# A change to a kernel

A Trainium2 kernel in raw Bass. Each change is traced through the code before it is run; then its result is given, and at the end why.

## The inputs

From the reference program:

~~~python
kernel_name = 'mk_flamingo_gated_d1_seqx_r4_55e778'
~~~

The reference program's inputs, by name, type and shape:

~~~text
x: float32 [4, 512, 512]
itok_BxS_13_99985: int32 [4, 512]
ctx_2048: float32 [4, 512, 512]
g_xattn: float32 [1]
g_ffn: float32 [1]
L0_ffn_gate_w: float32 [1408, 512]
L0_ffn_up_w: float32 [1408, 512]
L0_ffn_down_w: float32 [512, 1408]
L0_ffn_gate_s: float32 [1408]
L0_ffn_up_s: float32 [1408]
L0_ffn_down_s: float32 [512]
~~~

## The kernel

This version passes the check below. Parts that the changes do not touch are left out, as marked.

~~~python
from contextlib import ExitStack
import concourse.bass as bass
from concourse import mybir
from concourse.bass import ds
F32 = mybir.dt.float32
F32R = mybir.dt.float32r
FP16 = mybir.dt.float16
I32 = mybir.dt.int32
U32 = mybir.dt.uint32
ALU = mybir.AluOpType
ACT = mybir.ActivationFunctionType
AX = mybir.AxisListType.X
P = 128
TOKENS = 2048
D = 512
KC = D // P
EXPERTS = 4
VOCAB = 25000
PER_EXPERT = VOCAB // EXPERTS
TILES = TOKENS // P
STEPS = TILES + EXPERTS - 1
CT = TOKENS // P
INTER = 1408
IC = INTER // P
BLOCK = 4
BLOCKS = TILES // BLOCK
PIECE = INTER // 2
# ... lines 28 to 36 stand in the diff
LO_BITS = (1 << 12) - 1
PASSES = [(0, 0), (1, 0), (0, 1)]
CTX_WORDS = EXPERTS * KC * 2 * D
XBUF_WORDS = BLOCK * 2 * D
PREP_AT = {5: 0, 6: 1, 7: 2, 8: 3}
def ring_slot(k):
    return (k + 4) % RING
def row_slot(b, t):
    return (RING + BLOCK * b + t) % ROWS
def down_slot(c):
# ... lines 47 to 52 stand in the diff
    x1_v = scratch[0:TOKENS, :].rearrange("(t p) h -> p t h", p=P)
    with ExitStack() as ctx:
        def sb(name, shape, dt):
            return ctx.enter_context(nc.sbuf_tensor(name, shape, dt))
        def psum(name):
            return ctx.enter_context(nc.psum_tensor(name, [P, D], F32))
        def sem(name):
            return ctx.enter_context(nc.semaphore(name))
# ... lines 61 to 71 left out
        ident = sb("ident", [P, P], F32)
# ... lines 73 to 81 left out
        gg = sb("gg", [P, 2], F32)
        tg = sb("tg", [P, 2], F32)
        gidx = sb("gidx", [P, STEPS], U32)
        sidx = sb("sidx", [P, STEPS], U32)
# ... lines 86 to 91 stand in the diff
        checked = nc.alloc_sbuf_tensor_at("checked", [P, 2, D], I32, offset=spare)
        junk = nc.alloc_sbuf_tensor_at("junk", [P, PIECE], F32, offset=spare + 2 * D * 4)
        low_bits = tmp[:, :].bitcast(I32)
        wgu_bytes = 2 * KC * 2 * INTER * 4
        ctx_in_bytes = EXPERTS * KC * D * 4
        ctx_in = nc.alloc_sbuf_tensor_at("ctx_in", [P, EXPERTS, KC, D], F32,
                                         offset=wgu_base + wgu_bytes - ctx_in_bytes)
        route_at = [wgu_base + 3 * 2 * INTER * 4]
        def rt(name, shape, dt):
            count = 1
            for n in shape[1:]:
                count *= n
            at = route_at[0]
            route_at[0] = (at + count * (2 if dt == FP16 else 4) + 31) // 32 * 32
# ... lines 106 to 144 stand in the diff
        packed = rt("packed", [1, 2], I32)
        bank = [psum(f"bank{n}") for n in range(8)]
        z_ps, y_ps, g_ps, u_ps = bank[0], bank[1], bank[0], bank[1]
# ... lines 148 to 155 left out
        def xbuf(b):
            base = CTX_WORDS - XBUF_WORDS * (b % 2)
            return work[:, ds(base, XBUF_WORDS)]
        def xpart(b, u, s):
            base = CTX_WORDS - XBUF_WORDS * (b % 2)
            return work[:, ds(base + (2 * u + s) * D, D)]
        def hpart(s, last=False):
            if last:
                return hp[0][:, s, :]
            return work[:, CTX_WORDS + (2 + s) * D:CTX_WORDS + (3 + s) * D]
        def ctx_w(e, c, s):
            return work[:, ds(e * (KC * 2 * D) + (c * 2 + s) * D, D)]
        def down_w(c, s):
            return work[:, (c * 2 + s) * D:(c * 2 + s + 1) * D]
        names = """ids_in small_in consts route_pe route_sb route_step tables_ready
            piece_landed piece_hi piece_lo down_hi down_lo x_landed stored rows_a rows_b
            bn_parts bn_mv var_ready rstd_ready xn_ready xt_done xhi_ready xlo_ready
# ... lines 173 to 203 stand in the diff
                sp.dma_start(raw[:, ds(at, 1), :], gu_v[:, ds(row, 1), ds(half_, 1), :])\
                  .then_inc(S["piece_landed"], 16)
            for q in range(RAWS):
                if q:
                    sp.wait_ge(S["piece_landed"], 16 * q)
                piece(q % RAWS, q // 2, q % 2)
            def check_row(c):
                sp.dma_start(checked[:, ds(c % 2, 1), :], dw_v[ds(c, 1)].bitcast(I32)
                             .rearrange("c p h -> p c h")).then_inc(S["check_landed"], 16)
            check_row(0)
            sp.wait_ge(S["check_landed"], 16)
            check_row(1)
            def next_piece(q):
                *at, split, all_before = piece_at(q)
                sp.wait_ge(S["piece_landed"], all_before)
                hold(sp)
# ... lines 220 to 235 stand in the diff
                    at = row_slot(b, 2 * half_)
                    sp.dma_start(rows[:, at:at + 2, :], x1_v[:, t:t + 2, :]).then_inc(landed, 16)
                    if b == 0 and half_ == 0:
                        sp.wait_ge(S["stored"], 16 * 16)
            sp.wait_ge(S["stored"], 16 * (BLOCK + EXPERTS - 1))
# ... lines 241 to 247 left out
            sp.wait_ge(S["down_lo"], IC)
            load_rows(1)
            for b in range(2, BLOCKS):
                sp.wait_ge(S["out_stored"], 16 * BLOCK * (b - 1))
                load_rows(b)
            sp.wait_ge(S["out_stored"], 16 * BLOCK * (BLOCKS - 1))
            for t in range(BLOCK):
# ... lines 255 to 284 stand in the diff
                    .then_inc(S["stored"], 16)
            def inverse_std(m):
                pool.wait_ge(S["var_ready"], m + 1)
                pool.tensor_tensor(rstd[:, 0:1], ve[:, 0:1], half[:, :], ALU.pow)\
                    .then_inc(S["rstd_ready"], 1)
            def first_inverse_std(t):
# ... lines 291 to 325 stand in the diff
                    pool.wait_ge(S["index_now"], 2 * (k - 1))
                    hold(pool)
# ... lines 328 to 331 left out
            for k in range(14, STEPS + 1):
                if k + 2 < STEPS:
                    inverse_std(k + 2)
                elif k < STEPS:
# ... lines 336 to 347 stand in the diff
                        inverse_std(STEPS + BLOCK * (b + 1) + t)
                for u in range(BLOCK):
# ... lines 350 to 359 left out
                        rows[:, row_slot(b, t), :], None).then_inc(done, 16)
        @block.scalar
# ... lines 362 to 373 stand in the diff
            def h_hi(k, last=False):
                act.wait_ge(S["ht_done"], k + 1)
                act.activation(hpart(0, last), ht_ps[:, :], ACT.Copy).then_inc(S["hhi_ready"], 1)
            def silu(k):
                act.wait_ge(S["z_done"], k + 1)
                act.activation(sh[:, :], z_ps[:, :], ACT.Silu).then_inc(S["silu_ready"], 1)
            def piece_hi(q):
                act.wait_ge(S["piece_landed"], 16 * (q + 1))
                act.activation(wgu[:, ds(q // 2, 1), 0, ds(q % 2 * PIECE, PIECE)],
                               raw[:, ds(q % RAWS, 1), :], ACT.Copy).then_inc(S["piece_hi"], 1)
            def piece_sum(q):
# ... lines 385 to 393 stand in the diff
                silu(k)
                x_hi(k + 1, 0, 0)
# ... lines 396 to 434 left out
        def _(dve):
            steps = [0]
            def then(ins):
# ... lines 438 to 523 stand in the diff
                hold(dve)
                dve.bn_aggr(mv[:, 0, :], bn[:, 0, :]).then_inc(S["bn_mv"], 1)
# ... lines 526 to 543 left out
            def first_norm(t):
# ... lines 545 to 548 left out
                dve.tensor_scalar((tmp, xn)[t % 2][:, :], rows[:, row_slot(0, t), :],
                                  mv[:, 1 + t, 0:1], rstd[:, 1 + t:2 + t],
                                  ALU.subtract, ALU.mult).then_inc(S["xn_ready"], 1)
            def x_lo(m, b, u, turned=xt_ps):
                dve.wait_ge(S["xhi_ready"], m + 1)
# ... lines 554 to 560 stand in the diff
            def h_lo(k, last=False):
                dve.wait_ge(S["hhi_ready"], k + 1)
                dve.tensor_tensor(hpart(1, last), ht_ps[:, :], hpart(0, last).bitcast(F32), ALU.subtract)\
                   .then_inc(S["hlo_ready"], 1)
            def update(k):
                at = ring_slot(k)
                dve.wait_ge(S["y_done"], k + 1)
                dve.scalar_tensor_tensor(out=rows[:, ds(at, 1), :], in0=y_ps[:, :].unsqueeze(1),
                                         scalar=tg[:, 0:1], in1=rows[:, ds(at, 1), :],
                                         op0=ALU.mult, op1=ALU.add).then_inc(S["rows_ready"], 1)
            def piece_lo(q):
                dve.wait_ge(S["piece_hi"], q + 1)
                at = ds(q % 2 * PIECE, PIECE)
                dve.tensor_tensor(wgu[:, ds(q // 2, 1), 1, at], raw[:, ds(q % RAWS, 1), :],
                                  wgu[:, ds(q // 2, 1), 0, at].bitcast(F32), ALU.subtract)\
# ... lines 576 to 582 stand in the diff
                   .then_inc(S["bits_done"], 1)
            def step(k):
                h_lo(k - 1)
                norm(k + 1, ring_slot(k + 1))
                landed(k + 2)
                stats(k + 2, ring_slot(k + 2))
                piece_lo(k - 1)
# ... lines 590 to 627 stand in the diff
            first_stats(0)
            hidden(17)
# ... lines 630 to 633 left out
            dve.wait_ge(S["sums_done"], PIECES)
# ... lines 635 to 692 left out
            def add(b, u):
                at = row_slot(b, (u + 2) % BLOCK)
# ... lines 695 to 728 left out
                mlp_block(b)
            mlp_block(BLOCKS - 1, last=True)
# ... lines 731 to 746 stand in the diff
                pe.wait_ge(S["xn_ready"], STEPS + t + 1)
                for c in range(KC):
                    mm = pe.transpose(bank[2 + t][:, c * P:(c + 1) * P],
                                      (tmp, xn)[t % 2][:, c * P:(c + 1) * P], ident[:, :])
                mm.then_inc(S["xt_done"], 1)
            def turn_x(m):
                pe.wait_ge(S["xn_ready"], m + 1)
                if not isinstance(m, int) or m:
                    pe.wait_ge(S["xlo_ready"], m)
# ... lines 756 to 832 stand in the diff
                second_product(17, 2 if empty else 1, e=e_17)
                first_turn_x(2)
                first_turn_x(3)
# ... lines 836 to 842 stand in the diff
            with pe.If(no_18 > 0):
                last_tiles(empty=True)
            with pe.Else():
                last_tiles(empty=False)
            def inner_product(out_ps, b, row, c, passes):
                last = len(passes) * KC - 1
                for n in range(last + 1):
                    (w, s), h = passes[n // KC], n % KC
                    moving = xbuf(b).rearrange("p (u s h j) -> p s h u j", u=BLOCK, s=2, h=KC)[:, s, h]
                    mm = pe.matmul(out_ps[:, :], wgu[:, row + h, w, c * P:(c + 1) * P], moving,
                                   start=n == 0, stop=n == last)
                return mm
            def down_product(b, c, passes):
                pe.wait_ge(S["hlo_ready"], STEPS + IC * b + c + 1)
                pe.wait_ge(S["down_lo"], c + 1)
                for u in range(BLOCK):
# ... lines 859 to 862 left out
                    for n, (w, s) in enumerate(passes):
                        mm = pe.matmul(acc_ps[u][:, :], hslot(c)[:, s, u * P:(u + 1) * P],
# ... lines 865 to 920 left out
~~~

## The check

Each version is built for the chip and then run in the instruction-level simulator with its race detector on. The run must end, and the outputs must be finite and agree with the reference within bounds. A version can fail by a data race, a semaphore race, a deadlock, NaN or inf, wrong values, a read of memory that it has not written, or a refusal by the build. The simulator fills memory that was never written with NaN and refuses most reads of bytes that still belong to an earlier tile. The race detector takes semaphore waits and drains, with what follows from them, as order. Queue order serves between TensorE's matmuls and transposes, except in the row-tile case below; on another engine it does not order a compute instruction's write after an earlier compute instruction's read, whatever the distance. It also counts as data races, when nothing orders them, two engines on one PSUM bank and 32-partition quadrant, reads included; two matmuls from different row tiles of one tiling mode into one bank and quadrant; and two Pool instructions in which different Q7 cores both read or both write the same 16 partitions, the cores being counted from each operand's start partition. A wait on an engine's compute instruction covers its earlier compute instructions. Most reads of SBUF or PSUM bytes last written under another tensor's name are refused, padding included.

## Change 1, to the kernel above

~~~diff
--- before.py
+++ after.py
@@ -28,9 +28,9 @@
 PIECES = 2 * KC * 2
 RING = 6
 ROWS = 8
-POOL_LO = 5
-POOL_LO_NEXT = 7
-POOL_LO_LATE = 14
+ROUND = 1.5 * 2 ** 30
+CHECK_AT = 6
+FIRST = 2
 PACKED = 15
 RAWS = 4
 EPS = 1e-5
@@ -47,6 +47,7 @@
     return 2 + (c + 3) % 4
 def build(nc, x, ids, ctxT, g_x, g_f, guT, dwT, gate_s, up_s, down_s, out):
     scratch = nc.dram_tensor("x1_rows", [2 * TOKENS + STEPS * P, D], F32).ap()
+    by_rank = nc.dram_tensor("token_by_rank", [TOKENS, 1], U32).ap()
     ctx_v = ctxT.rearrange("e (c p) f -> e p c f", p=P)
     gu_v = guT.rearrange("(r p) (v n) -> p r v n", p=P, v=2)
     dw_v = dwT.rearrange("(c p) h -> c p h", p=P)
@@ -86,6 +87,8 @@
         oidx = sb("oidx", [P, TILES], U32)
         tiles = sb("tiles", [1, 2, STEPS], I32)
         inow = sb("inow", [P, 2], U32)
+        rank_i = sb("rank_i", [P, CT], U32)
+        token_i = sb("token_i", [P, CT], U32)
         hp = [nc.alloc_sbuf_tensor_at(f"hp{n}", [P, 2, D], F32R, offset=at) for n, at in enumerate(
             (raw_base, raw_base + 2 * D * 4, work_base + IC * 2 * D * 4))]
         spare = work_base + (CTX_WORDS + XBUF_WORDS // 2) * 4
@@ -106,39 +109,33 @@
             assert route_at[0] <= wgu_base + wgu_bytes - ctx_in_bytes
             return nc.alloc_sbuf_tensor_at(name, shape, dt, offset=at)
         ids_i = rt("ids_i", [P, CT], I32)
-        ids_f = rt("ids_f", [P, CT], F32)
-        at_least = rt("at_least", [P, EXPERTS + 1, CT], F32)
-        of = rt("of", [P, EXPERTS, CT], F32)
-        ones_f = rt("ones_f", [P, EXPERTS * CT], F32)
-        seen = rt("seen", [P, EXPERTS, CT], F32)
-        here = rt("here", [P, EXPERTS], F32)
-        here16 = rt("here16", [P, EXPERTS], FP16)
-        tri = rt("tri", [P, P], FP16)
+        bound = rt("bound", [P, EXPERTS - 1, CT], I32)
+        at_least = rt("at_least", [P, EXPERTS + 1, CT], FP16)
+        of = rt("of", [P, EXPERTS, CT], FP16)
+        ones_f = rt("ones_f", [P, EXPERTS * CT], FP16)
+        seen = rt("seen", [P, 1 + EXPERTS * CT], FP16)
+        not_before = rt("not_before", [P, P], FP16)
         ones16 = rt("ones16", [P, P], FP16)
-        before = rt("before", [P, 2, EXPERTS], F32)
-        pad_i = rt("pad_i", [P, EXPERTS], I32)
-        pad = rt("pad", [P, EXPERTS], F32)
-        pad_end = rt("pad_end", [P, EXPERTS], F32)
-        end = rt("end", [P, EXPERTS], F32)
-        small = [rt(f"small{n}", [P, EXPERTS], F32) for n in range(6)]
-        pos = [rt(f"pos{n}", [P, EXPERTS, CT], F32) for n in range(3)]
-        slot = rt("slot", [P, CT], F32)
-        shift = rt("shift", [P, CT], F32)
+        count, count_up, rounded, gap = [rt(f"small{n}", [P, EXPERTS], F32) for n in range(4)]
+        pad = rt("pad", [1, EXPERTS], F32)
+        pad_end = rt("pad_end", [1, EXPERTS], F32)
+        own_rank = rt("own_rank", [P, EXPERTS, CT], F32)
         rank = rt("rank", [P, CT], F32)
-        place_i = rt("place_i", [P, 2, CT], I32)
-        low_i = rt("low_i", [P, 2, CT], I32)
-        high_i = rt("high_i", [P, 2, CT], I32)
-        low = rt("low", [P, 2, CT], F32)
-        high = rt("high", [P, 2, CT], F32)
-        iota_p = rt("iota_p", [P, P], F32)
-        token = rt("token", [P, CT], F32)
+        slots = [rt(f"slots{n}", [P, CT], F32) for n in range(EXPERTS - 1)]
+        tile_up = rt("tile_up", [P, CT], F32)
+        minus_low = rt("minus_low", [P, CT], FP16)
+        high = rt("high", [P, CT], FP16)
+        rank_up = rt("rank_up", [P, CT], FP16)
+        token = rt("token", [P, CT], FP16)
+        token_0 = rt("token_0", [P, CT], FP16)
+        minus_j = rt("minus_j", [P, P, CT], FP16)
+        is_low = rt("is_low", [P, P, CT], FP16)
+        tile_of = rt("tile_of", [P, STEPS, CT], FP16)
+        is_high = rt("is_high", [P, STEPS, CT], FP16)
+        in_tile = rt("in_tile", [P, 2, STEPS, CT], FP16)
         dump = rt("dump", [P, STEPS], F32)
+        empty = rt("empty", [P, STEPS], F32)
         tile_at = rt("tile_at", [1, STEPS], F32)
-        is_low = [rt(f"is_low{n}", [P, CT, P], FP16) for n in range(2)]
-        is_high = rt("is_high", [P, CT, 3, STEPS], FP16)
-        is_high2 = rt("is_high2", [P, CT, TILES], FP16)
-        table = rt("table", [P, 3, STEPS], F32)
-        empty = rt("empty", [P, 2, STEPS], F32)
         owner = rt("owner", [1, 4, STEPS], F32)
         shifts = rt("shifts", [1, PACKED], I32)
         shifted = rt("shifted", [1, 2, PACKED], I32)
@@ -173,31 +170,28 @@
             z_done y_done silu_ready h_ready ht_done hhi_ready hlo_ready u_done rows_ready
             scaled gates_ready dsb_ready ctx_hi ctx_lo out_stored index_now held
             check_landed bits_done sums_done loose_step loose_ready loose_counted flag_ready
-            acc_done oidx_ready table_loaded""".split()
+            acc_done oidx_ready table_loaded low_ready first_ready rank_ready ranked bits_clear""".split()
         S = {n: sem(n) for n in names}
+        first_landed = [sem(f"first_landed{k}") for k in range(FIRST)]
         ctx_landed = [sem(f"ctx_landed{e}") for e in range(EXPERTS)]
         down_landed = [sem(f"down_landed{n}") for n in range(4)]
         last_stored = [sem(f"last_stored{t}") for t in range(BLOCK)]
         def hold(eng):
             eng.sem_inc(S["held"])
-        def ctx_lo(eng, n):
-            eng.wait_ge(S["ctx_hi"], n + 1)
-            eng.tensor_tensor(ctx_w(n // KC, n % KC, 1), ctx_in[:, n // KC, n % KC, :],
-                              ctx_w(n // KC, n % KC, 0).bitcast(F32), ALU.subtract)\
-               .then_inc(S["ctx_lo"], 1)
         block = ctx.enter_context(nc.Block())
         @block.sync
         def _(sp):
             sp.dma_start(ids_i[:, :], ids).then_inc(S["ids_in"], 16)
             for e in range(EXPERTS):
                 sp.dma_start(ctx_in[:, e], ctx_v[e]).then_inc(ctx_landed[e], 16)
-            sp.wait_ge(S["x_landed"], 16)
             for s, src in enumerate((gate_s, up_s)):
                 sp.dma_start(gs[:, s, :], src).then_inc(S["small_in"], 16)
             sp.wait_ge(S["table_loaded"], 1)
             for s, src in enumerate((g_x, g_f)):
                 sp.dma_start(gg[:, s:s + 1], src.partition_broadcast(P)).then_inc(S["small_in"], 16)
+            sp.wait_ge(first_landed[FIRST - 1], 16)
             sp.dma_start(dsb[:, :], down_s.partition_broadcast(P)).then_inc(S["small_in"], 16)
+            sp.wait_ge(S["x_landed"], 16)
             def piece_at(q):
                 return sp.snap(q % RAWS), sp.snap(q // 2), sp.snap(q % 2), sp.snap(q - RAWS + 1), sp.snap(16 * q)
             def piece(at, row, half_):
@@ -220,16 +214,26 @@
                 sp.wait_ge(S["piece_lo"], split)
                 hold(sp)
                 piece(*at)
-            with sp.Fori(RAWS, RAWS + IC - 2) as q:
+            checks_from = CHECK_AT + RAWS
+            with sp.Fori(RAWS, checks_from) as q:
                 next_piece(q)
-                c, c_before, c_checked = sp.snap(q - 2), sp.snap(16 * (q - 2)), sp.snap(q - 2)
+            with sp.Fori(checks_from, PIECES) as q:
+                next_piece(q)
+                before_q = CHECK_AT + RAWS - 2
+                c, c_before, c_checked = (sp.snap(q - before_q), sp.snap(16 * (q - before_q)),
+                                          sp.snap(q - before_q))
                 sp.wait_ge(S["check_landed"], c_before)
                 hold(sp)
                 sp.wait_ge(S["bits_done"], c_checked)
                 hold(sp)
                 check_row(c)
-            with sp.Fori(RAWS + IC - 2, PIECES) as q:
-                next_piece(q)
+            for c in range(2 + PIECES - checks_from, IC):
+                sp.wait_ge(S["check_landed"], 16 * c)
+                sp.wait_ge(S["bits_done"], c)
+                check_row(c)
+            sp.wait_ge(S["ranked"], 16 * CT)
+            sp.dma_start(oidx[:, :], by_rank.rearrange("(t p) o -> p (t o)", p=P))\
+              .then_inc(S["oidx_ready"], 16)
             def load_rows(b):
                 for half_, landed in enumerate((S["rows_a"], S["rows_b"])):
                     t = BLOCK * b + 2 * half_
@@ -255,30 +259,44 @@
                 sp.wait_ge(last_stored[t], 16)
         @block.gpsimd
         def _(pool):
+            exact = dict(allow_small_or_imprecise_dtypes=True)
             pool.memset(half[:, :], -0.5).then_inc(S["consts"], 1)
-            pool.memset(ident[:, :], 0.0).then_inc(S["consts"], 1)
+            pool.iota(bound[:, :, :], pattern=[[PER_EXPERT, EXPERTS - 1], [0, CT]], base=PER_EXPERT,
+                      channel_multiplier=0).then_inc(S["consts"], 1)
+            pool.memset(not_before[:, :], -1.0).then_inc(S["consts"], 1)
             pool.memset(ones16[:, :], 1.0).then_inc(S["consts"], 1)
-            pool.wait_ge(S["consts"], 3)
-            pool.affine_select(out=ident[:, :], in_=ident[:, :], compare_op=ALU.not_equal, fill=1.0,
+            pool.wait_ge(S["consts"], 4)
+            pool.affine_select(out=not_before[:, :], in_=not_before[:, :], compare_op=ALU.is_ge, fill=0.0,
                                base=0, pattern=[[-1, P]], channel_multiplier=1).then_inc(S["consts"], 1)
-            pool.affine_select(out=tri[:, :], in_=ones16[:, :], compare_op=ALU.is_gt, fill=0.0,
-                               base=0, pattern=[[1, P]], channel_multiplier=-1).then_inc(S["consts"], 1)
-            exact = dict(allow_small_or_imprecise_dtypes=True)
-            pool.iota(iota_p[:, :], pattern=[[1, P]], base=0, channel_multiplier=0, **exact)\
-                .then_inc(S["consts"], 1)
             pool.iota(token[:, :], pattern=[[1, CT]], base=0, channel_multiplier=CT, **exact)\
                 .then_inc(S["consts"], 1)
-            pool.iota(dump[:, :], pattern=[[P, STEPS]], base=TOKENS, channel_multiplier=1, **exact)\
+            pool.iota(minus_j[:, :, :], pattern=[[-1, P], [0, CT]], base=0, channel_multiplier=0, **exact)\
+                .then_inc(S["consts"], 1)
+            pool.iota(tile_of[:, :, :], pattern=[[P, STEPS], [0, CT]], base=0, channel_multiplier=0, **exact)\
+                .then_inc(S["consts"], 1)
+            pool.iota(dump[:, :], pattern=[[P, STEPS]], base=TOKENS + 1, channel_multiplier=1, **exact)\
                 .then_inc(S["consts"], 1)
             pool.iota(tile_at[:, :], pattern=[[P, STEPS]], base=0, channel_multiplier=0, **exact)\
                 .then_inc(S["consts"], 1)
             pool.iota(shifts[:, :], pattern=[[2, PACKED]], base=0, channel_multiplier=0)\
                 .then_inc(S["consts"], 1)
-            pool.wait_ge(S["consts"], 10)
-            def gather(at, index):
+            pool.iota(token_i[:, :], pattern=[[1, CT]], base=0, channel_multiplier=CT)\
+                .then_inc(S["consts"], 1)
+            pool.memset(ident[:, :], 0.0).then_inc(S["consts"], 1)
+            pool.wait_ge(S["consts"], 13)
+            pool.affine_select(out=ident[:, :], in_=ident[:, :], compare_op=ALU.not_equal, fill=1.0,
+                               base=0, pattern=[[-1, P]], channel_multiplier=1).then_inc(S["consts"], 1)
+            pool.memset(low_bits, 0).then_inc(S["bits_clear"], 1)
+            pool.wait_ge(S["consts"], 14)
+            def gather(at, index, landed=S["x_landed"]):
                 pool.indirect_dma_start(
                     rows[:, at, :], None, x, bass.IndirectOffsetOnAxis(ap=index, axis=0))\
-                    .then_inc(S["x_landed"], 16)
+                    .then_inc(landed, 16)
+            def place_tokens(c_from, c_to):
+                for c in range(c_from, c_to):
+                    pool.indirect_dma_start(
+                        by_rank, bass.IndirectOffsetOnAxis(ap=rank_i[:, c:c + 1], axis=0),
+                        token_i[:, c:c + 1], None).then_inc(S["ranked"], 16)
             def store(at, index):
                 pool.indirect_dma_start(
                     scratch, bass.IndirectOffsetOnAxis(ap=index, axis=0), rows[:, at, :], None)\
@@ -291,35 +309,35 @@
                 pool.wait_ge(S["var_ready"], STEPS + t + 2)
                 pool.tensor_tensor(rstd[:, 1 + t:3 + t], ve[:, 1 + t:3 + t],
                                    half[:, :].to_broadcast([P, 2]), ALU.pow).then_inc(S["rstd_ready"], 2)
-            pool.memset(low_bits, 0).then_inc(S["bits_done"], 1)
-            for n in range(POOL_LO):
-                ctx_lo(pool, n)
+            pool.wait_ge(S["first_ready"], 1)
+            gather(ring_slot(0), gidx[:, 0:1], first_landed[0])
             pool.wait_ge(S["tables_ready"], 1)
-            for k in range(5):
-                if k:
-                    pool.wait_ge(S["x_landed"], 16 * k)
-                gather(ring_slot(k), gidx[:, k:k + 1])
-                if k == 0:
-                    for n in range(POOL_LO, POOL_LO_NEXT):
-                        ctx_lo(pool, n)
-                if k == 1:
-                    inverse_std(0)
-                if k == 2:
-                    for n in range(POOL_LO_LATE, EXPERTS * KC):
-                        ctx_lo(pool, n)
-                    inverse_std(1)
+            gather(ring_slot(1), gidx[:, 1:2], first_landed[1])
+            gather(ring_slot(2), gidx[:, 2:3])
+            inverse_std(0)
+            pool.wait_ge(S["rank_ready"], 1)
+            place_tokens(0, 2)
+            inverse_std(1)
+            pool.wait_ge(S["x_landed"], 16)
+            gather(ring_slot(3), gidx[:, 3:4])
+            place_tokens(2, 5)
             inverse_std(2)
+            pool.wait_ge(S["x_landed"], 16 * 2)
+            gather(ring_slot(4), gidx[:, 4:5])
+            place_tokens(5, 9)
             inverse_std(3)
-            pool.wait_ge(S["x_landed"], 16 * 5)
+            pool.wait_ge(S["x_landed"], 16 * 3)
             gather(ring_slot(5), gidx[:, 5:6])
+            place_tokens(9, 13)
             pool.wait_ge(S["tables_ready"], 2)
             pool.wait_ge(S["rows_ready"], 1)
             store(ring_slot(0), sidx[:, 0:1])
+            place_tokens(13, CT)
             with pool.Fori(0, 2) as i:
                 for j in range(RING):
                     k = 2 + RING * i + j
                     inverse_std(k + 2)
-                    pool.wait_ge(S["x_landed"], 16 * (k + 4))
+                    pool.wait_ge(S["x_landed"], 16 * (k + 4 - FIRST))
                     pool.tensor_copy(inow[:, 0:1], gidx[:, ds(k + 4, 1)]).then_inc(S["index_now"], 1)
                     pool.wait_ge(S["stored"], 16 * (k - 1))
                     pool.tensor_copy(inow[:, 1:2], sidx[:, ds(k - 1, 1)]).then_inc(S["index_now"], 1)
@@ -336,12 +354,12 @@
                     first_inverse_std(2 * (k + 2 - STEPS))
                 if k + 4 < STEPS:
                     pool.wait_ge(S["stored"], 16 * (k - 1))
-                    pool.wait_ge(S["x_landed"], 16 * (k + 4))
+                    pool.wait_ge(S["x_landed"], 16 * (k + 4 - FIRST))
                     gather(ring_slot(k + 4), gidx[:, k + 4:k + 5])
                 pool.wait_ge(S["stored"], 16 * (k - 1))
                 pool.wait_ge(S["rows_ready"], k)
                 store(ring_slot(k - 1), sidx[:, k - 1:k])
-            pool.wait_ge(S["oidx_ready"], 1)
+            pool.wait_ge(S["oidx_ready"], 16)
             for b in range(BLOCKS):
                 if b + 1 < BLOCKS:
                     for t in range(BLOCK):
@@ -362,12 +380,10 @@
         def _(act):
             act.wait_ge(S["consts"], 1)
             act.activation(gg[:, 0:1], half[:, :], ACT.Silu).then_inc(S["table_loaded"], 1)
-            for e in range(EXPERTS):
+            def ctx_hi(e):
                 act.wait_ge(ctx_landed[e], 16)
                 for c in range(KC):
                     act.activation(ctx_w(e, c, 0), ctx_in[:, e, c, :], ACT.Copy).then_inc(S["ctx_hi"], 1)
-            act.wait_ge(S["small_in"], 16 * 5)
-            act.activation(tg[:, :], gg[:, :], ACT.Tanh).then_inc(S["gates_ready"], 1)
             def x_hi(m, b, u, turned=xt_ps):
                 act.wait_ge(S["xt_done"], m + 1)
                 act.activation(xpart(b, u, 0), turned[:, :], ACT.Copy).then_inc(S["xhi_ready"], 1)
@@ -385,9 +401,14 @@
                 act.wait_ge(S["piece_lo"], q + 1)
                 act.activation(junk[:, :], wgu[:, ds(q // 2, 1), 1, ds(q % 2 * PIECE, PIECE)].bitcast(F32),
                                ACT.Abs, accum_out=lo_sums[:, ds(q, 1)]).then_inc(S["sums_done"], 1)
+            for e in range(EXPERTS - 1):
+                ctx_hi(e)
             x_hi(0, 0, 0)
+            ctx_hi(EXPERTS - 1)
             silu(0)
             x_hi(1, 0, 0)
+            act.wait_ge(S["small_in"], 16 * 5)
+            act.activation(tg[:, :], gg[:, :], ACT.Tanh).then_inc(S["gates_ready"], 1)
             with act.Fori(1, PIECES + 1) as k:
                 h_hi(k - 1)
                 piece_hi(k - 1)
@@ -438,86 +459,84 @@
                 steps[0] += 1
                 ins.then_inc(S["route_step"], 1)
                 dve.wait_ge(S["route_step"], steps[0])
+            def over_tile(a):
+                return a[:, :].unsqueeze(1).to_broadcast([P, STEPS, CT])
             dve.memset(at_least[:, 0, :], 1.0)
             dve.memset(at_least[:, EXPERTS, :], 0.0)
+            dve.memset(seen[:, 0:1], 0.0)
             dve.memset(ones_f[:, :], 1.0)
+            dve.wait_ge(S["consts"], 2)
             dve.wait_ge(S["ids_in"], 16)
-            then(dve.tensor_copy(ids_f[:, :], ids_i[:, :]))
-            for e in range(1, EXPERTS):
-                ins = dve.tensor_scalar(at_least[:, e, :], ids_f[:, :], float(PER_EXPERT * e), None,
-                                        ALU.is_ge)
-            then(ins)
-            then(dve.tensor_tensor(of[:, :, :], at_least[:, 0:EXPERTS, :], at_least[:, 1:EXPERTS + 1, :],
-                                   ALU.subtract))
-            dve.tensor_tensor_scan(seen[:, :, :].rearrange("p e c -> p (e c)"), ones_f[:, :],
-                                   of[:, :, :].rearrange("p e c -> p (e c)"), 0.0, ALU.mult, ALU.add)
-            then(dve.tensor_reduce(here[:, :], of[:, :, :], AX, ALU.add))
-            dve.tensor_copy(here16[:, :], here[:, :]).then_inc(S["route_sb"], 1)
+            then(dve.tensor_tensor(at_least[:, 1:EXPERTS, :],
+                                   ids_i[:, :].unsqueeze(1).to_broadcast([P, EXPERTS - 1, CT]),
+                                   bound[:, :, :], ALU.is_ge))
+            dve.tensor_tensor(of[:, :, :], at_least[:, 0:EXPERTS, :], at_least[:, 1:EXPERTS + 1, :],
+                              ALU.subtract).then_inc(S["route_sb"], 1)
+            dve.wait_ge(S["route_sb"], 1)
+            dve.tensor_tensor_scan(seen[:, 1:], ones_f[:, :], of[:, :, :].rearrange("p e c -> p (e c)"), 0.0,
+                                   ALU.mult, ALU.add).then_inc(S["route_sb"], 1)
+            end, start = bank[2][:, 1:1 + EXPERTS], bank[2][:, 0:EXPERTS]
             dve.wait_ge(S["route_pe"], 1)
-            then(dve.tensor_copy(before[:, :, :].rearrange("p a e -> p (a e)"), bank[2][:, 0:2 * EXPERTS]))
-            then(dve.tensor_scalar(pad_i[:, :], before[:, 1, :], float(P - 1), None, ALU.add))
-            then(dve.tensor_scalar(pad_i[:, :], pad_i[:, :], -P, None, ALU.bitwise_and))
-            then(dve.tensor_copy(pad[:, :], pad_i[:, :]))
-            dve.tensor_tensor_scan(pad_end[:, :], ones_f[:, 0:EXPERTS], pad[:, :], 0.0, ALU.mult, ALU.add)
-            then(dve.tensor_tensor_scan(end[:, :], ones_f[:, 0:EXPERTS], before[:, 1, :], 0.0,
-                                        ALU.mult, ALU.add))
-            pad_start, start, offset, prior, first, gap = small
-            dve.tensor_tensor(pad_start[:, :], pad_end[:, :], pad[:, :], ALU.subtract)
-            dve.tensor_tensor(start[:, :], end[:, :], before[:, 1, :], ALU.subtract)
-            then(dve.tensor_tensor(prior[:, :], seen[:, :, CT - 1], here[:, :], ALU.subtract))
-            dve.tensor_tensor(gap[:, :], pad_start[:, :], start[:, :], ALU.subtract)
-            then(dve.tensor_tensor(offset[:, :], before[:, 0, :], pad_start[:, :], ALU.add))
-            then(dve.scalar_tensor_tensor(out=first[:, :], in0=offset[:, :], scalar=-1.0,
-                                          in1=prior[:, :], op0=ALU.add, op1=ALU.subtract))
-            def by_token(a):
-                return a[:, :].unsqueeze(2).to_broadcast([P, EXPERTS, CT])
-            then(dve.tensor_tensor(pos[0][:, :, :], seen[:, :, :], by_token(first), ALU.add))
-            dve.tensor_tensor(pos[1][:, :, :], pos[0][:, :, :], of[:, :, :], ALU.mult)
-            then(dve.tensor_tensor(pos[2][:, :, :], of[:, :, :], by_token(gap), ALU.mult))
-            dve.tensor_reduce(slot[:, :], pos[1][:, :, :].rearrange("p e c -> p c e"), AX, ALU.add)
-            then(dve.tensor_reduce(shift[:, :], pos[2][:, :, :].rearrange("p e c -> p c e"), AX, ALU.add))
-            dve.tensor_copy(place_i[:, 0, :], slot[:, :])
-            then(dve.tensor_tensor(rank[:, :], slot[:, :], shift[:, :], ALU.subtract))
-            then(dve.tensor_copy(place_i[:, 1, :], rank[:, :]))
-            dve.tensor_scalar(low_i[:, :, :], place_i[:, :, :], P - 1, None, ALU.bitwise_and)
-            then(dve.tensor_scalar(high_i[:, :, :], place_i[:, :, :], 7, None, ALU.logical_shift_right))
-            dve.tensor_copy(low[:, :, :], low_i[:, :, :])
-            then(dve.tensor_copy(high[:, :, :], high_i[:, :, :]))
-            dve.wait_ge(S["consts"], 10)
-            def per(a, n):
-                return a.unsqueeze(2).to_broadcast([P, CT, n])
-            def across(n):
-                return iota_p[:, 0:n].unsqueeze(1).to_broadcast([P, CT, n])
-            then(dve.tensor_tensor(is_high[:, :, 0, :], per(high[:, 0, :], STEPS), across(STEPS),
-                                   ALU.is_equal))
-            dve.tensor_tensor(is_high[:, :, 1, :], is_high[:, :, 0, :], per(token[:, :], STEPS), ALU.mult)
-            dve.tensor_tensor(is_high[:, :, 2, :], is_high[:, :, 0, :], per(rank[:, :], STEPS), ALU.mult)
-            for c in (slice(0, CT // 2), slice(CT // 2, CT)):
-                dve.tensor_tensor(is_low[0][:, c, :], per(low[:, 0, :], P)[:, c, :], across(P)[:, c, :],
-                                  ALU.is_equal).then_inc(S["route_sb"], 1)
-            dve.tensor_scalar(owner[:, 0, :], tile_at[:, :], pad_end[0:1, 0:1], None, ALU.is_ge)
-            then(dve.tensor_scalar(owner[:, 1, :], tile_at[:, :], pad_end[0:1, 1:2], None, ALU.is_ge))
-            then(dve.tensor_tensor(owner[:, 0, :], owner[:, 0, :], owner[:, 1, :], ALU.add))
-            then(dve.scalar_tensor_tensor(out=owner[:, 2, :], in0=tile_at[:, :],
-                                          scalar=pad_end[0:1, 2:3], in1=owner[:, 0, :],
-                                          op0=ALU.is_ge, op1=ALU.add))
+            dve.tensor_tensor(count[:, :], end, start, ALU.subtract)
+            then(dve.scalar_tensor_tensor(out=count_up[:, :], in0=end, scalar=(P - 1) / 2, in1=start,
+                                          op0=ALU.add, op1=ALU.subtract))
+            then(dve.tensor_scalar(rounded[:, :], count_up[:, :], (P + 1) / 2, ROUND, ALU.max, ALU.add))
             dve.wait_ge(S["route_pe"], 2)
-            dve.tensor_copy(gidx[:, :], bank[3][:, STEPS:2 * STEPS]).then_inc(S["tables_ready"], 1)
-            dve.tensor_scalar(owner[:, 3, :], tile_at[:, :], pad_end[0:1, 3:4], None, ALU.is_ge)
-            then(dve.tensor_copy(table[:, :, :].rearrange("p a k -> p (a k)"), bank[3][:, 0:3 * STEPS]))
+            then(dve.tensor_tensor(own_rank[:, :, :], of[:, :, :], bank[3][:, 0:EXPERTS * CT]
+                                   .rearrange("p (e c) -> p e c", e=EXPERTS), ALU.mult))
+            dve.scalar_tensor_tensor(out=gap[:, :], in0=rounded[:, :], scalar=ROUND, in1=count[:, :],
+                                     op0=ALU.subtract, op1=ALU.subtract)
+            then(dve.tensor_reduce(rank[:, :], own_rank[:, :, :].rearrange("p e c -> p c e"), AX, ALU.add))
+            before_gap = rank
+            for e in range(EXPERTS - 1):
+                then(dve.scalar_tensor_tensor(out=slots[e][:, :], in0=at_least[:, 1 + e, :],
+                                              scalar=gap[:, e:e + 1], in1=before_gap[:, :],
+                                              op0=ALU.mult, op1=ALU.add))
+                before_gap = slots[e]
+            slot = before_gap
+            dve.wait_ge(S["consts"], 7)
+            then(dve.tensor_scalar(tile_up[:, :], slot[:, :], -(P - 1) / 2, ROUND, ALU.add, ALU.add))
+            then(dve.scalar_tensor_tensor(out=minus_low[:, :], in0=tile_up[:, :], scalar=ROUND,
+                                          in1=slot[:, :], op0=ALU.subtract, op1=ALU.subtract))
+            dve.scalar_tensor_tensor(out=token_0[:, :], in0=tile_up[:, :], scalar=ROUND, in1=token[:, :],
+                                     op0=ALU.is_equal, op1=ALU.mult)
+            for h in (slice(0, CT // 2), slice(CT // 2, CT)):
+                dve.tensor_tensor(is_low[:, :, h],
+                                  minus_low[:, h].unsqueeze(1).to_broadcast([P, P, CT // 2]),
+                                  minus_j[:, :, h], ALU.is_equal).then_inc(S["low_ready"], 1)
+            dve.wait_ge(S["consts"], 14)
+            dve.tensor_scalar(high[:, :], tile_up[:, :], -ROUND, None, ALU.add)
+            then(dve.tensor_scalar(rank_up[:, :], rank[:, :], 1.0, None, ALU.add))
+            dve.tensor_scalar(pad[:, :], rounded[0:1, :], -ROUND, None, ALU.add)
+            then(dve.tensor_tensor(is_high[:, :, :], over_tile(high), tile_of[:, :, :], ALU.is_equal))
+            dve.tensor_tensor_scan(pad_end[:, :], at_least[0:1, 0, 0:EXPERTS], pad[:, :], 0.0,
+                                   ALU.mult, ALU.add)
+            dve.tensor_tensor(in_tile[:, 0, :, :], is_high[:, :, :], over_tile(token), ALU.mult)
+            dve.tensor_tensor(in_tile[:, 1, :, :], is_high[:, :, :], over_tile(rank_up), ALU.mult)\
+               .then_inc(S["route_sb"], 1)
+            dve.wait_ge(S["route_pe"], 3)
+            dve.tensor_copy(gidx[:, 0:1], bank[4][:, 0:1]).then_inc(S["first_ready"], 1)
+            then(dve.tensor_scalar(owner[:, 0, :], tile_at[:, :], pad_end[0:1, 0:1], None, ALU.is_ge))
+            then(dve.scalar_tensor_tensor(out=owner[:, 1, :], in0=tile_at[:, :], scalar=pad_end[0:1, 1:2],
+                                          in1=owner[:, 0, :], op0=ALU.is_ge, op1=ALU.add))
+            dve.scalar_tensor_tensor(out=owner[:, 2, :], in0=tile_at[:, :], scalar=pad_end[0:1, 2:3],
+                                     in1=owner[:, 1, :], op0=ALU.is_ge, op1=ALU.add)
+            then(dve.tensor_scalar(owner[:, 3, :], tile_at[:, :], pad_end[0:1, 3:4], None, ALU.is_ge))
+            of_slot = bank[5][:, 0:2 * STEPS]
+            dve.wait_ge(S["route_pe"], 4)
+            dve.tensor_copy(gidx[:, 1:STEPS], of_slot[:, 1:STEPS]).then_inc(S["tables_ready"], 1)
             dve.tensor_copy(tiles[:, :, :], owner[:, 2:4, :])
-            then(dve.tensor_scalar(empty[:, 0, :], table[:, 0, :], -1.0, 1.0, ALU.mult, ALU.add))
+            then(dve.scalar_tensor_tensor(out=empty[:, :], in0=of_slot[:, STEPS:], scalar=0.0,
+                                          in1=dump[:, :], op0=ALU.is_equal, op1=ALU.mult))
             for i in range(2):
                 dve.tensor_tensor(shifted[:, i, :], tiles[:, 0, 1 - i:1 - i + PACKED], shifts[:, :],
                                   ALU.logical_shift_left)
-            then(dve.tensor_tensor(empty[:, 1, :], empty[:, 0, :], dump[:, :], ALU.mult))
-            dve.tensor_tensor(sidx[:, :], empty[:, 1, :], table[:, 2, :], ALU.add)\
-               .then_inc(S["tables_ready"], 1)
+            dve.scalar_tensor_tensor(out=sidx[:, :], in0=empty[:, :], scalar=-1.0, in1=of_slot[:, STEPS:],
+                                     op0=ALU.add, op1=ALU.add).then_inc(S["tables_ready"], 1)
+            dve.tensor_copy(rank_i[:, :], rank[:, :]).then_inc(S["rank_ready"], 1)
+            dve.wait_ge(S["rank_ready"], 1)
             dve.tensor_reduce(packed[:, :], shifted[:, :, :], AX, ALU.bitwise_xor)\
                .then_inc(S["tables_ready"], 1)
-            dve.tensor_tensor(is_low[1][:, :, :], per(low[:, 1, :], P), across(P), ALU.is_equal)
-            dve.tensor_tensor(is_high2[:, :, :], per(high[:, 1, :], TILES), across(TILES), ALU.is_equal)\
-               .then_inc(S["route_step"], 1)
             def stats(m, at):
                 dve.bn_stats(bn[:, 0, :], rows[:, ds(at, 1), :]).then_inc(S["bn_parts"], 1)
                 dve.wait_ge(S["bn_parts"], m + 1)
@@ -554,7 +573,10 @@
                 dve.tensor_tensor(xpart(b, u, 1), turned[:, :], xpart(b, u, 0).bitcast(F32), ALU.subtract)\
                    .then_inc(S["xlo_ready"], 1)
             def landed(k):
-                dve.wait_ge(S["x_landed"], 16 * (k + 1))
+                if isinstance(k, int) and k < FIRST:
+                    dve.wait_ge(first_landed[k], 16)
+                else:
+                    dve.wait_ge(S["x_landed"], 16 * (k + 1 - FIRST))
             def hidden(k):
                 dve.wait_ge(S["silu_ready"], k + 1)
                 dve.tensor_tensor(sh[:, :], z_ps[:, :], sh[:, :], ALU.mult).then_inc(S["h_ready"], 1)
@@ -576,7 +598,8 @@
                    .then_inc(S["piece_lo"], 1)
             def check(c):
                 dve.wait_ge(S["check_landed"], 16 * (c + 1))
-                dve.wait_ge(S["bits_done"], c + 1)
+                dve.wait_ge(S["bits_done"], c)
+                hold(dve)
                 dve.scalar_tensor_tensor(out=low_bits.unsqueeze(1), in0=checked[:, ds(c % 2, 1), :],
                                          scalar=LO_BITS, in1=low_bits.unsqueeze(1),
                                          op0=ALU.bitwise_and, op1=ALU.bitwise_or)\
@@ -590,38 +613,42 @@
                 hidden(k)
                 x_lo(k + 1, 0, 0)
                 update(k - 1)
+            def ctx_lo(n_from, n_to):
+                for n in range(n_from, n_to):
+                    e, c = n // KC, n % KC
+                    dve.wait_ge(S["ctx_hi"], n + 1)
+                    dve.tensor_tensor(ctx_w(e, c, 1), ctx_in[:, e, c, :], ctx_w(e, c, 0).bitcast(F32),
+                                      ALU.subtract).then_inc(S["ctx_lo"], 1)
+            ctx_lo(0, 3)
             landed(0)
             stats(0, ring_slot(0))
-            dve.wait_ge(S["route_step"], steps[0] + 1)
-            dve.tensor_tensor(is_high2[:, :, :], is_high2[:, :, :], per(token[:, :], TILES), ALU.mult)\
-               .then_inc(S["route_sb"], 1)
-            dve.wait_ge(S["ctx_lo"], POOL_LO_NEXT)
+            ctx_lo(3, 4)
             norm(0, ring_slot(0))
-            ctx_lo(dve, 7)
-            ctx_lo(dve, 8)
+            ctx_lo(4, 6)
             x_lo(0, 0, 0)
-            ctx_lo(dve, 9)
-            ctx_lo(dve, 10)
             landed(1)
             stats(1, ring_slot(1))
-            ctx_lo(dve, 11)
+            ctx_lo(6, 7)
             norm(1, ring_slot(1))
-            ctx_lo(dve, 12)
-            ctx_lo(dve, 13)
+            ctx_lo(7, 9)
             hidden(0)
             x_lo(1, 0, 0)
             landed(2)
             stats(2, ring_slot(2))
+            ctx_lo(9, 10)
             dve.wait_ge(S["gates_ready"], 1)
-            with dve.Fori(1, IC + 1) as k:
+            step(1)
+            ctx_lo(10, 13)
+            step(2)
+            ctx_lo(13, 16)
+            with dve.Fori(3, CHECK_AT) as k:
                 step(k)
-                check(k - 1)
-            dve.wait_ge(S["route_pe"], 3)
-            dve.tensor_copy(oidx[:, :], bank[4][:, 0:TILES]).then_inc(S["oidx_ready"], 1)
-            dve.wait_ge(S["bits_done"], IC + 1)
+            dve.wait_ge(S["bits_clear"], 1)
+            with dve.Fori(CHECK_AT, PIECES + 1) as k:
+                step(k)
+                check(k - CHECK_AT)
+            dve.wait_ge(S["bits_done"], IC)
             dve.tensor_reduce(loose[:, 1:2], low_bits, AX, ALU.max).then_inc(S["loose_step"], 1)
-            with dve.Fori(IC + 1, PIECES + 1) as k:
-                step(k)
             h_lo(16)
             norm(18, ring_slot(18))
             dve.wait_ge(S["rows_a"], 16)
@@ -731,16 +758,25 @@
             finish(BLOCKS - 1)
         @block.tensor
         def _(pe):
-            pe.wait_ge(S["consts"], 9)
+            pe.wait_ge(S["consts"], 5)
             pe.wait_ge(S["route_sb"], 1)
-            pe.matmul(bank[2][:, 0:EXPERTS], tri[:, :], here16[:, :], start=True, stop=True)
-            pe.matmul(bank[2][:, EXPERTS:2 * EXPERTS], ones16[:, :], here16[:, :], start=True, stop=True)\
-              .then_inc(S["route_pe"], 1)
+            so_far = bank[3][:, 0:EXPERTS * CT]
+            pe.matmul(so_far, not_before[:, :], of[:, :, :].rearrange("p e c -> p (e c)"),
+                      start=True, stop=False)
+            pe.wait_ge(S["route_sb"], 2)
+            pe.matmul(bank[2][:, 0:1 + EXPERTS], ones16[:, :], seen[:, 0:1 + EXPERTS * CT:CT],
+                      start=True, stop=True).then_inc(S["route_pe"], 1)
+            pe.matmul(so_far, ones16[:, :], seen[:, 1:], start=False, stop=True).then_inc(S["route_pe"], 1)
             for c in range(CT):
                 if c % (CT // 2) == 0:
-                    pe.wait_ge(S["route_sb"], 2 + c // (CT // 2))
-                mm = pe.matmul(bank[3][:, 0:3 * STEPS], is_low[0][:, c, :],
-                               is_high[:, c, :, :].rearrange("p a k -> p (a k)"),
+                    pe.wait_ge(S["low_ready"], 1 + c // (CT // 2))
+                mm = pe.matmul(bank[4][:, 0:1], is_low[:, :, c], token_0[:, c:c + 1],
+                               start=c == 0, stop=c == CT - 1)
+            mm.then_inc(S["route_pe"], 1)
+            pe.wait_ge(S["route_sb"], 3)
+            for c in range(CT):
+                mm = pe.matmul(bank[5][:, 0:2 * STEPS], is_low[:, :, c],
+                               in_tile[:, :, :, c].rearrange("p a k -> p (a k)"),
                                start=c == 0, stop=c == CT - 1)
             mm.then_inc(S["route_pe"], 1)
             def first_turn_x(t):
@@ -756,77 +792,70 @@
                 for c in range(KC):
                     mm = pe.transpose(xt_ps[:, c * P:(c + 1) * P], xn[:, c * P:(c + 1) * P], ident[:, :])
                 mm.then_inc(S["xt_done"], 1)
-            def expert_product(out_ps, part, e):
+            def expert_product(out_ps, part, e, hi_ready, lo_ready, ctx_ready=None):
                 last = len(PASSES) * KC - 1
                 for n in range(last + 1):
                     (s, w), c = PASSES[n // KC], n % KC
+                    if n == 0:
+                        pe.wait_ge(*hi_ready)
+                    if n == KC:
+                        pe.wait_ge(*lo_ready)
+                    if n == 2 * KC and ctx_ready:
+                        pe.wait_ge(S["ctx_lo"], ctx_ready)
                     mm = pe.matmul(out_ps[:, :], part(s)[:, c * P:(c + 1) * P], ctx_w(e, c, w),
                                    start=n == 0, stop=n == last)
                 return mm
             def expert(k):
                 return pe.value_load(tiles[0:1, 0, ds(k, 1)], min_val=0, max_val=EXPERTS - 1)
-            def first_product(k, e=None):
+            def first_product(k, e=None, ctx_ready=None):
                 e = expert(k) if e is None else e
-                expert_product(z_ps, lambda s: xpart(0, 0, s), e).then_inc(S["z_done"], 1)
+                expert_product(z_ps, lambda s: xpart(0, 0, s), e, (S["xhi_ready"], k + 1),
+                               (S["xlo_ready"], k + 1), ctx_ready).then_inc(S["z_done"], 1)
             def turn_h(k):
                 pe.wait_ge(S["h_ready"], k + 1)
                 for c in range(KC):
                     mm = pe.transpose(ht_ps[:, c * P:(c + 1) * P], sh[:, c * P:(c + 1) * P], ident[:, :])
                 mm.then_inc(S["ht_done"], 1)
             def second_product(k, tiles_done=1, e=None):
-                expert_product(y_ps, lambda s: hpart(s, last=isinstance(k, int) and k == STEPS - 1),
-                               expert(k) if e is None else e).then_inc(S["y_done"], tiles_done)
-            def before_first(k):
-                pe.wait_ge(S["xlo_ready"], k + 1)
-            def before_second(k):
-                pe.wait_ge(S["hlo_ready"], k + 1)
+                e = expert(k) if e is None else e
                 if not isinstance(k, int) or k:
                     pe.wait_ge(S["rows_ready"], k)
-            pe.wait_ge(S["route_sb"], 4)
-            for c in range(CT):
-                mm = pe.matmul(bank[4][:, 0:TILES], is_low[1][:, c, :], is_high2[:, c, :],
-                               start=c == 0, stop=c == CT - 1)
-            mm.then_inc(S["route_pe"], 1)
+                expert_product(y_ps, lambda s: hpart(s, last=isinstance(k, int) and k == STEPS - 1), e,
+                               (S["hhi_ready"], k + 1), (S["hlo_ready"], k + 1))\
+                    .then_inc(S["y_done"], tiles_done)
             pe.wait_ge(S["tables_ready"], 3)
-            e_0 = expert(0)
             these, ones_before = [pe.value_load(packed[0:1, i:i + 1], min_val=0, max_val=4 ** PACKED - 1)
                                   for i in range(2)]
-            e_0_split = pe.snap(KC * e_0 + KC)
             turn_x(0)
-            before_first(0)
-            pe.wait_ge(S["ctx_lo"], e_0_split)
-            hold(pe)
-            first_product(0, e_0)
+            first_product(0, 0, ctx_ready=KC)
             turn_x(1)
             turn_h(0)
-            pe.wait_ge(S["ctx_lo"], EXPERTS * KC)
-            def expert_step(k, e=None, e_before=None):
-                before_first(k)
-                first_product(k, e)
+            def expert_step(k, e=None, e_before=None, ctx_ready=None):
+                first_product(k, e, ctx_ready)
                 turn_x(k + 1)
-                before_second(k - 1)
                 second_product(k - 1, e=e_before)
                 turn_h(k)
-            with pe.Fori(1, PACKED + 1) as k:
+            def experts_at(k):
                 by = pe.snap(2 * (k - 1))
-                expert_step(k, *(pe.snap((word >> by) & (EXPERTS - 1), min_val=0, max_val=EXPERTS - 1)
-                                 for word in (these, ones_before)))
+                return [pe.snap((word >> by) & (EXPERTS - 1), min_val=0, max_val=EXPERTS - 1)
+                        for word in (these, ones_before)]
+            for k in range(1, EXPERTS):
+                expert_step(k, *experts_at(k), ctx_ready=KC * (k + 1))
+            with pe.Fori(EXPERTS, PACKED + 1) as k:
+                expert_step(k, *experts_at(k))
             expert_step(PACKED + 1)
-            before_first(17)
             first_product(17)
             turn_x(18)
-            before_second(16)
             second_product(16)
             turn_h(17)
             first_turn_x(0)
             first_turn_x(1)
-            before_first(18)
             def last_tiles(empty):
                 if empty:
+                    pe.wait_ge(S["xlo_ready"], STEPS)
                     pe.sem_inc(S["z_done"], 1)
                 else:
                     first_product(18)
-                before_second(17)
                 pe.wait_ge(S["loose_ready"], 1)
                 pe.matmul(ht_ps[0:1, 0:1], loose[:, 3:4], half[:, :], start=True, stop=True)\
                   .then_inc(S["loose_counted"], 1)
@@ -836,7 +865,6 @@
                 pe.wait_ge(S["flag_ready"], 1)
                 turn_h(18)
                 if not empty:
-                    before_second(18)
                     second_product(18)
             e_17 = expert(17)
             no_18 = pe.value_load(tiles[0:1, 1, STEPS - 1:STEPS], min_val=0, max_val=1)
~~~

### Trace

1. The diff, in order.
- Constants: `ROUND`, `CHECK_AT = 6`, `FIRST = 2`. New DRAM table `by_rank`; new SBUF `rank_i`, `token_i`.
- Route tables inside `wgu` are replaced, mostly by FP16.
- New semaphores `first_landed[0..1]`, `low_ready`, `first_ready`, `rank_ready`, `ranked`, `bits_clear`. `ctx_lo` moves to DVE.
- SP: row checks move to pieces 10 to 15 plus a tail, and `oidx` is loaded from `by_rank`.
- Pool: new constants, early gathers, sixteen `place_tokens` DMAs.
- ACT: `ctx_hi` is split and Tanh moves later.
- DVE: routing is rewritten, `landed` renumbered, checks moved.
- PE: routing uses banks 2 to 5; products wait for hi and lo parts separately.

2. Is there room? The area starts at row 3 and ends before `ctx_in`: 90112 - 32768 - 33792 = 23552 bytes. The largest tables are `minus_j` and `is_low` at 4096 each and `in_tile` at 1216. The rounded total is about 13.7 KB, so it fits. `rank_i` and `token_i`, which late DMAs read, are outside `wgu`.

3. Pool constants. Counts: `half` 1, `bound` 2, `not_before` 3, `ones16` 4, wait 4, select 5, `token` 6, `minus_j` 7, `tile_of` 8, `dump` 9, `tile_at` 10, `shifts` 11, `token_i` 12, `ident` 13, wait 13, select 14. DVE waits 2 before `bound`, 7 before `token` and `minus_j`, and 14 before the others; PE waits 5. Each wait covers its reads.

4. Is the rounding right? At 1.5*2^30 the fp32 spacing is 128. Count 0 gives max(63.5, 64.5), rounded to 128; count 128 gives 191.5, rounded to 128; count 129 gives 192.5, rounded to 256. Each expert has at least one tile and the total stays within 19, so fixed expert 0 in `first_product(0, 0, ...)` is right. Slot 127 gives 63.5, tile 0; slot 128 gives 64.5, tile 128. The FP16 values reach 2048 for `rank_up` and 2304 in multiples of 128, all exact.

5. Is the rank right? `not_before` is -1 where p >= j. Bank 3 adds all cumulative counts through (e,c) and subtracts this column's tokens at p >= j, leaving the tokens ahead. `seen[:, 0:65:16]` has five elements, which yield starts and ends in bank 2. The bank 3 group starts once and stops once, with only bank 2 touched between. The formulas close.

6. Operands. `dve.tensor_tensor(count[:, :], end, start, ALU.subtract)` has both inputs in `bank[2]`, and so has `count_up`. The Trainium skill's "PSUM — Partial Sum Buffer" page allows a VectorE instruction at most one tensor input from PSUM; with two the second reads as zeros and no error is reported. Taken literally `start` becomes 0, `count` becomes the cumulative end, and gaps and padding go wrong. Whether the builder refuses or the simulator copies this is not stated. This is a serious open risk.

7. DVE dependencies in routing. `at_least` is waited before `of`, `of` before the scan, and `rounded`, `rank`, `slots`, `tile_up` and `minus_low` each by `then`. `pad` is followed by `then(is_high)`, which covers it before the scan reads it.

8. Who orders `pad_end`? It is written by `dve.tensor_tensor_scan(pad_end[:, :], ...)` without an increment. Two `in_tile` products follow, the second raising `route_sb` to 3. DVE then executes `dve.wait_ge(S["route_pe"], 3)`, a `gidx` copy, and `owner[:, 0, :]` reading `pad_end[0:1, 0:1]` as scalar.

9. Does `route_pe` 3 cover it? PE raises `route_pe` to 3 on the bank 4 group, which waits only for `low_ready` 1 and 2. Those come from the `is_low` halves, before the scan. PE waits `route_sb` 3 only afterwards, for bank 5 and `route_pe` 4. The last `route_step` wait before the read is the one on `is_high`, also before the scan. The next covers `owner[:, 0, :]` itself, after its read. So no wait lies between the write and the first read of `pad_end`. Three DVE operations intervene, but the detector takes waits and drains as order. The "VectorE: DVE Perf Modes" page says the DRAIN does not make a same-engine read after write safe, though one intervening operation removed the stale read on silicon. This is an unordered pair on every schedule.

10. Neighbouring reads by contrast: `tiles` is covered by `then(empty)`; `shifted` has two operations after it and still gets a `rank_ready` wait before `packed`.

11. Gathers. Gathers 0 and 1 use their own semaphores; gather 2 brings `x_landed` to 16, gather 3 waits 16, gather 4 waits 32, gather 5 waits 48. At k=2 the wait is 16*4, the four issued. `landed(2)` waits 16. These close.

12. Checks. Row 2 is issued at q=10, needing `piece_lo` 7 and `bits_done` 2, both from step 7. Row 7 at q=15 needs `bits_done` 7, from step 12. The tail issues rows 8, 9, 10; the last needs `bits_done` 10 from step 15, and check 10 runs in step 16. That is eleven checks and no cycle. `bits_clear` covers the memset.

13. `by_rank`. Sixteen DMAs write distinct ranks, SP waits 16*16 = 256, the full count, then loads `oidx`; Pool waits 16. Values and completion close, provided the detector follows the indirect addresses.

14. PE. `first_product` waits `xhi_ready` before high parts, `xlo_ready` at n=4 and `ctx_lo` at n=8, for low context of expert 0 at 4; later steps ask for 8, 12, 16. DVE supplies 16 before step 3, where `ctx_ready` is 16. Step 1 asks 8, supplied before `hidden(0)`. No cycle is seen.

15. Weighing. The two-PSUM-input operations could mean a refusal or wrong values, depending on unstated handling. The uncovered `pad_end` read follows from printed lines alone and holds on every schedule. The forecast is a data race on `pad_end` between the scan and the owner comparison.

Verdict before the run: it fails with a data race (chance of passing: 32 in 100).

### Result

The version was refused by the build.

~~~text
ValueError: Your last dimension for token_by_rank ap.ap=[[1, 128], [128, 16]] isn't contiguous! This results in O(n) DMAs for 1 element each. Fix or silence with `dma_start(..., allow_slow_non_contiguous=True)` or `with nc.allow_non_contiguous_dma(reason=...)`, which add [1, 1] padding
  line 946, in kernel: build(nc, *args, out)
  line 182, in build: @block.sync
  line 235, in _: sp.dma_start(oidx[:, :], by_rank.rearrange("(t p) o -> p (t o)", p=P))\
~~~

## Trying a fix

The message refuses the `oidx` load, `ap.ap=[[1, 128], [128, 16]]` being its DRAM source `token_by_rank`. `by_rank` has `TOKENS` rows of one word, and `rearrange("(t p) o -> p (t o)", p=P)` puts rank `t * 128 + p` at partition p, column t. The last dimension therefore steps 128 words 16 times, one element per run. The change set this off by loading `oidx` from DRAM; before, DVE copied it from `bank[4]`. The repair must keep the rank order that `place_tokens` writes and give each source a last dimension of unit step. One load per tile does this: rows `t * P` to `(t + 1) * P` fill column t. Reordering the table instead would need new index arithmetic for `rank_i`. Sixteen loads raise `oidx_ready` to 256, so Pool's wait must grow too. No other printed load has this form.

~~~diff
--- before.py
+++ after.py
@@ -233,6 +233,7 @@
                 check_row(c)
             sp.wait_ge(S["ranked"], 16 * CT)
-            sp.dma_start(oidx[:, :], by_rank.rearrange("(t p) o -> p (t o)", p=P))\
-              .then_inc(S["oidx_ready"], 16)
+            for t in range(TILES):
+                sp.dma_start(oidx[:, t:t + 1], by_rank[t * P:(t + 1) * P, :])\
+                  .then_inc(S["oidx_ready"], 16)
             def load_rows(b):
                 for half_, landed in enumerate((S["rows_a"], S["rows_b"])):
@@ -360,5 +361,5 @@
                 pool.wait_ge(S["rows_ready"], k)
                 store(ring_slot(k - 1), sidx[:, k - 1:k])
-            pool.wait_ge(S["oidx_ready"], 16)
+            pool.wait_ge(S["oidx_ready"], 16 * TILES)
             for b in range(BLOCKS):
                 if b + 1 < BLOCKS:
~~~

Each source becomes 128 consecutive words with a last dimension of size 1, so the refusal should go. SP still waits for all sixteen table writes, and Pool waits for 16 * 16 = 256, the full sum of sixteen disjoint loads. Two risks stay from the trace: the unwaited read of `pad_end` in steps 8 and 9, and the two PSUM inputs in step 6. Either may now show, which holds the chance near even. Chance of passing: 62 in 100.

The patched version was refused by the build.

~~~text
AssertionError: tensor_tensor: in0 and in1 cannot both be in PSUM; an instruction reads at most one non-scalar input from PSUM (copy one to SBUF first)
  line 947, in kernel: build(nc, *args, out)
  line 456, in build: @block.vector
  line 481, in _: dve.tensor_tensor(count[:, :], end, start, ALU.subtract)
~~~

### A second try, on top of the first

The first fault is gone: the build now passes SP's block, and another fault that the refusal hid shows, the one that step 6 of the trace raised. The assertion stops at `count`, whose `end` and `start` are both slices of `bank[2]`, so `in0` and `in1` are both in PSUM. `count_up` takes the same pair and would be refused next. The other two-input routing operations that read PSUM read `bank[3]` or `of_slot` beside an SBUF tensor. The repair must bring at least one of the two into SBUF. One copy of the five columns to `edges`, after `route_pe` 1 and with a `then`, serves both operations and keeps the arithmetic. `edges` takes 20 bytes, rounded to 32. The patch also puts a `then` on the `pad_end` scan, since steps 8 and 9 hold: no wait lies between that write and its first read by `owner`.

~~~diff
--- before.py
+++ after.py
@@ -118,4 +118,5 @@
         ones16 = rt("ones16", [P, P], FP16)
         count, count_up, rounded, gap = [rt(f"small{n}", [P, EXPERTS], F32) for n in range(4)]
+        edges = rt("edges", [P, 1 + EXPERTS], F32)
         pad = rt("pad", [1, EXPERTS], F32)
         pad_end = rt("pad_end", [1, EXPERTS], F32)
@@ -477,6 +478,7 @@
             dve.tensor_tensor_scan(seen[:, 1:], ones_f[:, :], of[:, :, :].rearrange("p e c -> p (e c)"), 0.0,
                                    ALU.mult, ALU.add).then_inc(S["route_sb"], 1)
-            end, start = bank[2][:, 1:1 + EXPERTS], bank[2][:, 0:EXPERTS]
+            end, start = edges[:, 1:1 + EXPERTS], edges[:, 0:EXPERTS]
             dve.wait_ge(S["route_pe"], 1)
+            then(dve.tensor_copy(edges[:, :], bank[2][:, 0:1 + EXPERTS]))
             dve.tensor_tensor(count[:, :], end, start, ALU.subtract)
             then(dve.scalar_tensor_tensor(out=count_up[:, :], in0=end, scalar=(P - 1) / 2, in1=start,
@@ -511,6 +513,6 @@
             dve.tensor_scalar(pad[:, :], rounded[0:1, :], -ROUND, None, ALU.add)
             then(dve.tensor_tensor(is_high[:, :, :], over_tile(high), tile_of[:, :, :], ALU.is_equal))
-            dve.tensor_tensor_scan(pad_end[:, :], at_least[0:1, 0, 0:EXPERTS], pad[:, :], 0.0,
-                                   ALU.mult, ALU.add)
+            then(dve.tensor_tensor_scan(pad_end[:, :], at_least[0:1, 0, 0:EXPERTS], pad[:, :], 0.0,
+                                        ALU.mult, ALU.add))
             dve.tensor_tensor(in_tile[:, 0, :, :], is_high[:, :, :], over_tile(token), ALU.mult)
             dve.tensor_tensor(in_tile[:, 1, :, :], is_high[:, :, :], over_tile(rank_up), ALU.mult)\
~~~

Both subtractions now read SBUF only, and the waits on `route_step` order the copy before them and the scan before `owner`. The added `then` calls keep their own count through `steps`, and 32 bytes fit beside about 13.7 KB in 23552. What remains is that nothing after this line has been built or run yet: a further refusal, or a race in the rewritten waits or the table in DRAM, may still show. Chance of passing: 62 in 100.

The patched version passed the check.

The run confirms the patched version, which was not run on a chip. It ends both refusals: each load's source has a last dimension that the builder accepts, and `edges` is in SBUF. For the loads this satisfies the builder's test alone: they still move one word per partition, 2048 single words in all, so the cost that the message names stays. It gives up the single `oidx` load and adds a copy and two waits on DVE. In the first try, that the repair must "give each source a last dimension of unit step" is false: the message also offers an allowance. "must bring at least one" is false: PE could deliver the differences. "no wait lies between" is false: `route_pe` 3 does, without covering the scan. The `pad_end` hunk was not tested alone.

## Why change 1 failed

The first rule is the builder's: in raw Bass, as here, without the caller's allowance, a `dma_start` needs a contiguous last dimension. The Trainium skill, "DMA: Bandwidth & Descriptors", gives the cost: a strided last dimension lowers to one descriptor per element. The second is also an assertion of the builder: at most one non-scalar input from PSUM. Before the change, `before` was copied out of `bank[2]`, and the arithmetic read that copy in SBUF.

On a chip. The build refuses this version, so no program exists and nothing reaches a chip.

The trace in hindsight. Step 13 went wrong. It looked at the `by_rank` load only for distinct ranks and the full count, and wrote "Values and completion close". It never formed the access pattern, taking a correct, ordered load for an accepted one. Step 1 had listed this load as new.

Step 6 named a real fault and left open how it would show. The second run settles that for `count`: the build refuses it. `count_up`, with the same pair, was never reached in that form.

Steps 8 and 9 find rightly that `route_pe` 3 does not cover the `pad_end` scan. Step 9's "no wait lies between" is false as worded: that wait lies between, without covering the scan. No run shows a race there, and the patched version passed with a `then` on the scan, so whether the detector would have objected stays open. A refusal by the build comes before any race detector, so step 15 was wrong to forecast the race as the outcome.

To carry over. When a change adds a `dma_start` with a rearranged DRAM operand, write out its [step, count] pairs and check that the last dimension is contiguous, or that the call carries the allowance, before tracing semaphores or values. Count the PSUM tensor inputs of each new VectorE instruction too: what the build refuses comes before any race.
